# A change to a kernel

A Trainium2 kernel in raw Bass. Each change is traced through the code before it is run; then its result is given, and at the end why.

## The inputs

From the reference program:

~~~python
kernel_name = 'mk_hybrid_d1_jaxref_r8_fc5d6f'
~~~

The reference program's inputs, by name, type and shape:

~~~text
L0_attn_a_x: float32 [1, 2048, 128]
L0_attn_a_adaptive_scale: float32 [16]
L0_attn_a_Wq: float32 [1024, 128]
L0_attn_a_bq: float32 [1024]
L0_attn_a_Wk: float32 [1024, 128]
L0_attn_a_bk: float32 [1024]
L0_attn_a_Wv: float32 [1024, 128]
L0_attn_a_bv: float32 [1024]
L0_attn_a_Wo: float32 [128, 1024]
L0_attn_a_bo: float32 [128]
L0_attn_a_gamma: float32 [128]
L0_attn_a_beta: float32 [128]
L0_attn_b_w_aq: float32 [128, 8, 128]
L0_attn_b_w_ak: float32 [128, 8, 128]
L0_attn_b_w_av: float32 [128, 8, 128]
L0_attn_b_w_ao: float32 [8, 128, 128]
L0_ffn_W1: float32 [128, 512]
L0_ffn_b1: float32 [512]
L0_ffn_W2: float32 [512, 128]
L0_ffn_b2: float32 [128]
~~~

## The kernel

This version passes the check below. Parts that the changes do not touch are left out, as marked.

~~~python
from contextlib import ExitStack
import numpy as np
import concourse.bass as bass
from concourse import mybir
F32 = mybir.dt.float32
F32R = mybir.dt.float32r
F16 = mybir.dt.float16
I32 = mybir.dt.int32
ALU = mybir.AluOpType
ACT = mybir.ActivationFunctionType
X_AXIS = mybir.AxisListType.X
P = 128
T = 2048
D = 128
TILES = T // P
BLK = 512
BLOCKS = T // BLK
BT = BLK // P
EPS = 1e-5
HA, DA = 16, 64
SCALE_A = DA ** -0.5
ITER_A = HA // 2
UNITS_A = 2 * BLOCKS
STEPS_A = TILES // 2
G_A = UNITS_A * STEPS_A
SLOTS_A = 4
LAG_A = 3
# ... lines 28 to 33 left out
V1_AT = 2
V2_AT = V1_AT + DA
VCOL = V2_AT + DA
HB, DB = 8, 128
VB = DB + 1
ITER_B = HB // 2
UNITS_B = 2 * BLOCKS
# ... lines 41 to 47 stand in the diff
AUX = 2 * BT
def steps_b(qb):
    return BT * (qb + 1)
G_B = 2 * sum(steps_b(q) for q in range(BLOCKS))
def ring_items_a(ul, step, first, last):
    hs, qb = divmod(ul, BLOCKS)
    ahead, at = (1, 2 * step + 4) if step < 6 else (2, 2 * step - 12)
    items = []
    if not (last and ul + ahead >= UNITS_A):
        items += [("max", ahead, at), ("max", ahead, at + 1)]
    if step == 6 and not (last and ul + 1 == UNITS_A):
        items += [("rows", 1)]
    if ((ul - 1) % UNITS_A) // BLOCKS == 1 and not (first and ul == 0):
        items += [("turned",)] if step == 3 else [("output",)] if step == 7 else []
# ... lines 62 to 71 left out
def ring_items_b(ul, step, first, last):
# ... lines 73 to 86 left out
    if not (first and ul == 0):
        items += [("turned",)] if step == 2 else [("output",)] if step == 3 else []
# ... lines 89 to 97 left out
RING_A = count_items(ring_items_a, UNITS_A, lambda ul: STEPS_A)
RING_B = count_items(ring_items_b, UNITS_B, lambda ul: steps_b(ul % BLOCKS))
RING_A_LAST = count_items(ring_items_a, UNITS_A, lambda ul: STEPS_A, last=True)
assert RING_B % 2 == 0
LEAD_A = BLOCKS + 2 + 16 + 1 + 4
ROWS_LEAD = BLOCKS + 2 + 16
LEAD_B = 2 * BLOCKS + BLOCKS + (BT + 1) + (2 * BT + 1) + 1
SKIP = 2
END_A = LEAD_A - SKIP + (ITER_A - 1) * RING_A + RING_A_LAST + 2
def number_items_a():
    table, n = {}, LEAD_A
    for it in range(ITER_A):
        for ul in range(UNITS_A):
            for step in range(STEPS_A):
                items = ring_items_a(ul, step, it == 0, it == ITER_A - 1)
                table[(it * UNITS_A + ul) * STEPS_A + step] = [(n + i, item) for i, item in enumerate(items)]
                n += len(items)
# ... lines 115 to 120 stand in the diff
    return max(n for g in range((head - 1) * BLOCKS * STEPS_A, head * BLOCKS * STEPS_A)
               for n, item in ITEMS_A[g] if item[0] == "values")
def build(nc, x, adaptive_scale, Wq, bq, Wk, bk, Wv, bv, Wo, bo, gamma, beta,
          w_aq, w_ak, w_av, w_ao, W1, b1, W2, b2, rope_cos, rope_sin, out):
    ctx = ExitStack()
    with ctx:
        def sb(name, shape, dt=F32):
            return ctx.enter_context(nc.sbuf_tensor(name, shape, dt))
# ... lines 129 to 132 left out
        X = sb("X", [P, TILES, D])
        XN = sb("XN", [P, TILES, D])
        XNT = sb("XNT", [P, T])
# ... lines 136 to 158 left out
        SHARED = sb("SHARED", [P, max(HA * WCOL + HA + 8 * D + T, 2 * T + HB * D)])
        W1s = sb("W1s", [P, INTER])
        W2s = sb("W2s", [P, CH, D])
        ident = sb("ident", [P, P])
        rowmask = sb("rowmask", [AUX, BT, P])
        bo_b = sb("bo_b", [P, D])
        gamma_b = sb("gamma_b", [P, D])
        beta_b = sb("beta_b", [P, D])
        b2_b = sb("b2_b", [P, D])
        b1c = sb("b1c", [P, CH])
        eps = sb("eps", [P, 1])
        stats = sb("stats", [P, BT, 6])
# ... lines 171 to 176 stand in the diff
        rden = sb("rden", [P, BT])
        ones_f = sb("ones_f", [P, P])
        bv_col = sb("bv_col", [P, HA // 2])
        vsum = sb("vsum", [P, 1])
        vbound = sb("vbound", [P, 1])
        vexp = sb("vexp", [P, 1])
# ... lines 183 to 205 left out
        WoT = SHARED[:, wo_at:wo_at + 8 * D].rearrange("p (j c) -> p j c", c=D)
        A2 = SHARED[:, wo_at + 8 * D:wo_at + 8 * D + T].rearrange("p (t c) -> p t c", c=D)
        XH, XL = XNT[:, 0:T // 2].bitcast(F16), XNT[:, T // 2:T].bitcast(F16)
        COS = SHARED[:, 0:T]
        SIN = SHARED[:, T:2 * T]
        WAO = SHARED[:, 2 * T:2 * T + HB * D].rearrange("p (h c) -> p h c", c=D)
# ... lines 212 to 223 left out
        HID = [VP[:, :, :, :].rearrange("p a t c -> p (a t c)")[:, 0:2 * CH * BLK].bitcast(F32),
               PAB[:, 0:CH * BLK]]
        HID = [h.rearrange("p (j q) -> p j q", j=CH) for h in HID]
        mask_raw = F[:, 0, 0:2 * P].rearrange("p (a c) -> p a c", a=2)
        ST = [pb(f"ST{i}", [P, 2 * BLK]) for i in range(2)]
        RING = [pb(f"RING{i}", [P, BLK]) for i in range(2)]
# ... lines 230 to 235 stand in the diff
        x_in = [sem(f"x_in{b}") for b in range(BLOCKS)]
        w_in = sem("w_in")
        vw_in = sem("vw_in")
        c_in = sem("c_in")
        fw_in = sem("fw_in")
        consts = sem("consts")
# ... lines 242 to 244 left out
        var_ready = sem("var_ready")
        std_ready = sem("std_ready")
        rstd_ready = sem("rstd_ready")
        y_applied = sem("y_applied")
        y_ready = sem("y_ready")
        xn_ready = sem("xn_ready")
        xnt_put = sem("xnt_put")
        xnt_ready = sem("xnt_ready")
# ... lines 253 to 276 left out
        hid_put = sem("hid_put")
        hid_ready = sem("hid_ready")
# ... lines 279 to 283 left out
        def phase(n):
# ... lines 285 to 287 left out
            s.ring_taken = sem(f"ring_taken_{n}")
# ... lines 289 to 299 left out
        sa, sbb = phase("a"), phase("b")
        def wait(eng, s, value):
            if not isinstance(value, int) or value > 0:
                eng.wait_ge(s, value)
        def move_queries(eng, hs, blk):
            q = slice(blk * BLK, (blk + 1) * BLK)
            high, low = HS[:, blk, :], LS[:, blk, :]
            for dst, src in ((QL16[hs][0:DA, q], high[0:DA, :]), (QL16[hs][DA:P, q], low[0:DA, :]),
                             (QH16[hs][DA:P, q], high[0:DA, :])):
                eng.dma_start(dst, src).then_inc(parts_moved[blk], 16)
        def move_keys(eng, hs, blk):
            q = slice(blk * BLK, (blk + 1) * BLK)
            high, low = HS[:, blk, :], LS[:, blk, :]
            for dst, src in ((KH16[hs][0:DA, q], high[DA:P, :]), (KH16[hs][DA:P, q], high[DA:P, :]),
                             (KL16[hs][DA:P, q], low[DA:P, :])):
                eng.dma_start(dst, src).then_inc(parts_moved[blk], 16)
        block = ctx.enter_context(nc.Block())
        @block.sync
        def _(sp):
            xin = x[0].rearrange("(t p) c -> p t c", p=P)
            for b in range(BLOCKS):
                sp.dma_start(X[:, b * BT:(b + 1) * BT, :], xin[:, b * BT:(b + 1) * BT, :]).then_inc(x_in[b], 16)
# ... lines 322 to 330 left out
            for dst, src in ((bo_b, bo), (gamma_b, gamma), (beta_b, beta), (b2_b, b2)):
                sp.dma_start(dst[:, :], src.partition_broadcast(P)).then_inc(c_in, 16)
            sp.dma_start(b1c[:, :], b1.rearrange("(j p) -> p j", p=P), allow_slow_non_contiguous=True
                         ).then_inc(fw_in, 16)
            sp.dma_start(W1s[:, :], W1).then_inc(fw_in, 16)
            sp.dma_start(W2s[:, :, :], W2.rearrange("(j p) n -> p j n", p=P)).then_inc(fw_in, 16)
            wait(sp, wt_put, 8)
# ... lines 338 to 340 left out
            for blk in range(BLOCKS):
                sp.wait_ge(sa.ring_taken, blk + 1)
                move_queries(sp, 0, blk)
            for g in range(ITER_A * G_A):
                head = g // STEPS_A // BLOCKS
                for n, item in ITEMS_A[g]:
                    if item[0] == "project":
                        sp.wait_ge(sa.ring_taken, n + 1)
                        wait(sp, sa.scores, head * BLOCKS * STEPS_A)
                        move_keys(sp, (head + 1) % 2, item[1])
                        move_queries(sp, (head + 1) % 2, item[1])
            wait(sp, sa.ring_taken, END_A)
# ... lines 353 to 356 left out
            for b in range(BLOCKS):
                wait(sp, x_ready, BLOCKS + b + 1)
                sp.dma_start(oout[:, b * BT:(b + 1) * BT, :], X[:, b * BT:(b + 1) * BT, :]).then_inc(out_done, 16)
            wait(sp, out_done, 16 * BLOCKS)
        @block.gpsimd
        def _(pool):
            tick = [0]
            def link(ins):
                tick[0] += 1
                ins.then_inc(pchain, 1)
                pool.wait_ge(pchain, tick[0])
            link(pool.memset(ident[:, :], 0.0))
            pool.affine_select(out=ident[:, :], in_=ident[:, :], compare_op=ALU.not_equal, fill=1.0, base=0,
                               pattern=[[-1, P]], channel_multiplier=1).then_inc(consts, 1)
            link(pool.memset(mask_raw, 0.0))
# ... lines 372 to 375 left out
            link(pool.memset(rowmask[:, :, :], 0.0))
            for half in range(2):
                ins = pool.affine_select(out=rowmask[:, :, :], in_=rowmask[:, :, :], compare_op=ALU.not_equal,
                                         fill=1.0, base=-half * BT, pattern=[[-1, BT], [0, P]],
                                         channel_multiplier=1)
                if half == 0:
                    link(ins)
            ins.then_inc(consts, 1)
            for i in range(2):
                pool.memset(QH16[i][0:DA, :], 0.0)
                link(pool.memset(KL16[i][0:DA, :], 0.0))
# ... lines 387 to 389 left out
            for i in range(4):
                pool.wait_ge(wh_ready, i + 1)
                pool.tensor_tensor(WL[:, i * 4:i * 4 + 4, 0:P], w_scaled[:, i * 4:i * 4 + 4, :],
                                   WH[:, i * 4:i * 4 + 4, 0:P], ALU.subtract).then_inc(wl_ready, 1)
            pool.wait_ge(vw_in, 48)
            pool.wait_ge(vscale_ready, 2)
            pool.wait_ge(qk_summed, 2)
            pool.tensor_tensor(bv_wide, bv_col[:, :].unsqueeze(2).broadcast_to((P, 8, P)),
                               vup[:, 0:1].unsqueeze(2).broadcast_to((P, 8, P)), ALU.mult).then_inc(bv_ready, 1)
            def p_low(step, g):
                pool.wait_ge(sa.exps, g + 1)
                wait(pool, sa.pv, g - SLOTS_A + 1)
# ... lines 402 to 407 stand in the diff
                               ALU.add).then_inc(xbo, 1)
            pool.tensor_tensor(X[:, :, :], X[:, :, :], beta_b[:, :].unsqueeze(1).broadcast_to((P, TILES, D)),
                               ALU.add).then_inc(xbo, 1)
# ... lines 411 to 421 stand in the diff
                    "p z a c -> p (z a c)"))
                pool.tensor_copy(WST[:, par, 2 * DB:3 * DB], WVB[:, bass.ds(head, 1), :].rearrange(
                    "p z c -> p (z c)")).then_inc(sbb.wst_ready, 1)
            stage_b(0, 0)
            def rope_sum_b(j, item):
                pool.wait_ge(sbb.ring_taken, item + 1)
                s = j % 2
                pool.tensor_tensor(F[:, s, :], F[:, s, :], SWAP[:, s, :], ALU.add).then_inc(sbb.rope_summed, 1)
            def low_b(hs, j, index):
# ... lines 431 to 433 left out
                pool.tensor_tensor(low[hs][:, q], F[:, j % 2, :], high[hs][:, q].bitcast(F32),
                                   ALU.subtract).then_inc(sbb.operands_ready, 1)
# ... lines 436 to 460 left out
        def _(act):
            def deviations(n):
                act.wait_ge(var_ready, n + 1)
                slot = n % SLOTS_LN
                act.activation(std[:, slot, :], meanvar[:, slot, :, 1], ACT.Sqrt, bias=eps[:, :]
                               ).then_inc(std_ready, 1)
            def transposed_block(n, bank):
                act.wait_ge(xnt_put, n + 1)
                b = n % BLOCKS
                act.activation(XNT[:, b * BLK:(b + 1) * BLK], bank, ACT.Copy).then_inc(xnt_ready, 1)
            act.wait_ge(const_r, 1)
            for b in range(BLOCKS):
                deviations(b)
            act.wait_ge(w_in, 80)
            for half in range(2):
                act.activation(PAB[:, half * 8 * P:(half + 1) * 8 * P].rearrange("p (h c) -> p h c", c=P),
                               wqk_raw[:, half * 8:half * 8 + 8, :], ACT.Square, scale=16.0).then_inc(squared, 1)
# ... lines 478 to 480 left out
            def high_block(b):
                act.wait_ge(xnt_put, b + 1)
                act.activation(XH[:, b * BLK:(b + 1) * BLK], O[b % 2][:, :], ACT.Copy).then_inc(xh_ready, 1)
# ... lines 484 to 489 left out
            for b in range(2):
                high_block(2 + b)
                act.wait_ge(sa.ring_taken, b + 1)
                move_keys(act, 0, b)
            act.wait_ge(vscale_ready, 2)
            for i in range(2):
                act.wait_ge(wt_put, 4 + i + 1)
                act.activation(WH[:, i * 8:(i + 1) * 8, WV_AT:WCOL], QUARTER[i].rearrange("p (a c) -> p a c", c=DA),
                               ACT.Copy, scale=vup[:, 0:1]).then_inc(wv_high, 1)
            for b in range(2, BLOCKS):
                act.wait_ge(sa.ring_taken, b + 1)
                move_keys(act, 0, b)
            for i in range(2):
                act.wait_ge(wt_put, 6 + i + 1)
                act.activation(WoT[:, i * 4:i * 4 + 4, :], QUARTER[2 + i].rearrange("p (a c) -> p a c", c=P),
                               ACT.Copy, scale=vdown[:, 0:1]).then_inc(wt_act, 1)
            for g in range(ITER_A * G_A):
                u, step = divmod(g, STEPS_A)
                wait(act, p_low_ready, g - PR_SLOTS + 1)
# ... lines 509 to 512 left out
                wait(act, sa.pv, g - SLOTS_A + 1)
                act.activation(PA[:, step % SLOTS_A, :], ST[step % 2][:, :], ACT.Exp, scale=scale
                               ).then_inc(sa.exps, 1)
            def relus(r, b):
                for j in range(CH):
                    n = (r * BLOCKS + b) * CH + j
                    act.wait_ge(hid_put, n + 1)
# ... lines 520 to 538 stand in the diff
            def high_part_b(hs, j, index, scores_before):
                act.wait_ge(sbb.rope_summed, index + 1)
                wait(act, sbb.scores, scores_before)
                q = slice(j // 2 * BLK, (j // 2 + 1) * BLK)
                high = (QH, KH)[j % 2]
                act.activation(high[hs][:, q], F[:, j % 2, :], ACT.Copy).then_inc(sbb.high_ready, 1)
            for b in range(BLOCKS):
                transposed_block(2 * BLOCKS + b, O[0][:, :])
                if b + 2 < BLOCKS:
                    deviations(3 * BLOCKS + b + 2)
                for j in (2 * b, 2 * b + 1):
                    high_part_b(0, j, j, 0)
            def fill(parity, slot, c0):
                act.activation(SB[parity][:, c0:BLK], MB[:, slot, c0:BLK], ACT.Copy).then_inc(sbb.filled, 1)
            act.wait_ge(sbb.primed, 1)
            act.wait_ge(sbb.ring_taken, LEAD_B)
            for step in range(2):
                fill(step, 0, step * P)
            def exps_b(it, first=False, last=False):
# ... lines 558 to 560 left out
                for ul in range(UNITS_B):
# ... lines 562 to 564 left out
                    for step in range(n):
                        c0 = max(0, step - BT * qb) * P
                        act.wait_ge(sbb.scores, g + 1)
                        wait(act, sbb.pv, g - 1)
# ... lines 569 to 579 left out
                        elif spread is not None:
                            if step + 2 == n:
                                act.wait_ge(sbb.ring_taken, spread + 1)
# ... lines 583 to 593 left out
            for b in range(3):
                deviations(4 * BLOCKS + b)
            transposed_block(3 * BLOCKS, O[0][:, :])
            deviations(4 * BLOCKS + 3)
            for b in range(BLOCKS):
                if b + 1 < BLOCKS:
                    transposed_block(3 * BLOCKS + b + 1, O[0][:, :])
                relus(1, b)
        @block.vector
        def _(dve):
            tick = [0]
            def link(ins):
                ins.then_inc(chain, 1)
                tick[0] += 1
                dve.wait_ge(chain, tick[0])
            def statistics(n, b, src):
                for i in range(BT):
                    ins = dve.bn_stats(stats[:, i, :], src[:, b * BT + i, :])
                link(ins)
                for i in range(BT):
                    ins = dve.bn_aggr(meanvar[:, n % SLOTS_LN, i, :], stats[:, i, :])
# ... lines 615 to 627 stand in the diff
            dve.wait_ge(x_in[0], 16)
            statistics(0, 0, X)
            for b in range(BLOCKS):
                if b + 1 < BLOCKS:
                    dve.wait_ge(x_in[b + 1], 16)
                    dve.wait_ge(var_ready, b + 1)
                    statistics(b + 1, b + 1, X)
                normalise(b, b)
# ... lines 636 to 639 left out
            def bound_heads():
                dve.memset(qk_parts[:, :, :], 0.0)
                dve.wait_ge(w_in, 80)
                link(dve.tensor_scalar(score0[:, :], sraw, SCALE_A, None, ALU.mult))
                dve.wait_ge(bias_put, 1)
                dve.tensor_tensor(biases[0:DA, :], RING[1][0:DA, 0:HA], score0[0:DA, :], ALU.mult)
                link(dve.tensor_copy(biases[DA:P, :], RING[1][DA:P, 0:HA]))
                dve.scalar_tensor_tensor(bias_squares[:, :], biases[:, :], 2.0, biases[:, :], ALU.mult, ALU.mult)
                dve.wait_ge(squared, 2)
                link(dve.tensor_reduce(qk_sums[:, :], PAB[:, 0:HA * P].rearrange("p (h c) -> p h c", c=P), X_AXIS,
                                       ALU.add))
                for _ in range(2):
                    link(dve.tensor_tensor(qk_sums[0:DA, :], qk_sums[0:DA, :], score0[0:DA, :], ALU.mult))
                dve.tensor_tensor(qk_parts[0:DA, 0, :], qk_sums[0:DA, :], bias_squares[0:DA, :], ALU.add
                                  ).then_inc(qk_summed, 1)
                dve.tensor_tensor(qk_parts[DA:P, 1, :], qk_sums[DA:P, :], bias_squares[DA:P, :], ALU.add
                                  ).then_inc(qk_summed, 1)
            def scale_heads():
                dve.wait_ge(qk_total_put, 1)
                total = RING[0][:, 2 * HA:4 * HA].rearrange("p (a h) -> p a h", a=2)
                link(dve.tensor_scalar(qk_bound[:, :, :], total, 4.0, 1e35, ALU.max, ALU.min))
                link(dve.tensor_scalar(qk_exp[:, :, :].bitcast(I32), qk_bound[:, :, :].bitcast(I32), 1, 0x7F800000,
                                       ALU.arith_shift_right, ALU.bitwise_and))
                dve.tensor_scalar(qk_up[:, :, :].bitcast(I32), qk_exp[:, :, :].bitcast(I32), -1.0,
                                  float(204 << 23), ALU.mult, ALU.add)
                link(dve.tensor_scalar(qk_down[:, :, :].bitcast(I32), qk_exp[:, :, :].bitcast(I32), 1.0,
                                       float(50 << 23), ALU.mult, ALU.add))
                dve.tensor_tensor(qk_table[:, :, 0], qk_up[:, 0, :], score0[:, :], ALU.mult)
                link(dve.tensor_copy(qk_table[:, :, 1], qk_up[:, 1, :]))
                dve.tensor_tensor(exp_scale[:, :], qk_down[:, 0, :], qk_down[:, 1, :], ALU.mult)
                dve.scalar_tensor_tensor(lifts[:, :], qk_up[:, 0, :], LIFT / ROW_UNIT, qk_up[:, 1, :], ALU.mult,
                                         ALU.mult)
                dve.tensor_tensor(QKB[0:DA, :], biases[0:DA, :], qk_up[0:DA, 0, :], ALU.mult)
                link(dve.tensor_tensor(QKB[DA:P, :], biases[DA:P, :], qk_up[DA:P, 1, :], ALU.mult))
            bound_heads()
            dve.wait_ge(squared, 3)
            dve.tensor_reduce(vsum[:, :], PR[:, 0, :], X_AXIS, ALU.add).then_inc(vsum_ready, 1)
            def power_of_two():
# ... lines 678 to 681 left out
                dve.tensor_scalar(vup[:, :].bitcast(I32), vexp[:, :].bitcast(I32), -1.0, float(204 << 23),
                                  ALU.mult, ALU.add).then_inc(vscale_ready, 1)
                dve.tensor_scalar(vdown[:, :].bitcast(I32), vexp[:, :].bitcast(I32), 1.0, float(50 << 23),
                                  ALU.mult, ALU.add).then_inc(vscale_ready, 1)
            def low_block(b):
                dve.wait_ge(xh_ready, b + 1)
                q = slice(b * BLK, (b + 1) * BLK)
                dve.tensor_tensor(XL[:, q], O[b % 2][:, :], XH[:, q], ALU.subtract).then_inc(xnt_ready, 1)
            scale_heads()
            for i in range(4):
                dve.wait_ge(wt_put, i + 1)
                dve.tensor_tensor(w_scaled[:, i * 4:i * 4 + 4, :].rearrange("p h (a c) -> p h a c", c=DA),
                                  QUARTER[i].rearrange("p (h a c) -> p h a c", a=2, c=DA),
                                  qk_table[:, i * 4:i * 4 + 4, :].unsqueeze(3).broadcast_to((P, 4, 2, DA)),
                                  ALU.mult).then_inc(wt_dve, 1)
            power_of_two()
            def take_projected_a(head, blk, bank, item):
                dve.wait_ge(sa.ring_put, item + 1)
                wait(dve, parts_moved[blk], head * MOVES * 16)
                bias = QKB[:, head:head + 1]
                link(dve.tensor_scalar(HS[:, blk, :], bank[:, :], bias, None, ALU.add))
                dve.scalar_tensor_tensor(LS[:, blk, :], bank[:, :], bias, HS[:, blk, :],
                                         ALU.add, ALU.subtract).then_inc(sa.ring_taken, 1)
            def take_values_a(hs, half, bank, item):
# ... lines 706 to 709 left out
                dve.tensor_tensor(vp[:, :, V2_AT:VCOL], vf, vp[:, :, V1_AT:V2_AT], ALU.subtract
                                  ).then_inc(sa.ring_taken, 1)
            def take_max(s, bank, item, qt, c, width, chunks, last):
                dve.wait_ge(s.ring_put, item + 1)
                dve.reduce_max(maxes[:, qt, c:c + 1], bank[:, 0:width], X_AXIS).then_inc(s.ring_taken, 1)
                if last:
                    dve.wait_ge(s.ring_taken, item + 1)
                    link(dve.tensor_reduce(negmax[:, :], maxes[:, :, 0:chunks], X_AXIS, ALU.max, negate=True))
                    link(dve.tensor_copy(negparts[:, 0:BT].bitcast(F32R), negmax[:, :]))
                    dve.tensor_tensor(negparts[:, BT:AUX], negmax[:, :], negparts[:, 0:BT],
                                      ALU.subtract).then_inc(s.max_ready, 1)
            def take_max_a(bank, item, i, head):
                dve.wait_ge(sa.ring_put, item + 1)
                dve.reduce_max(maxes[:, i // BLOCKS, i % BLOCKS:i % BLOCKS + 1], bank[:, :], X_AXIS
                               ).then_inc(sa.ring_taken, 1)
                if i == 15:
                    dve.wait_ge(sa.ring_taken, item + 1)
                    link(dve.tensor_reduce(negmax[:, :], maxes[:, :, :], X_AXIS, ALU.max, negate=True))
                    dve.tensor_scalar(negparts[:, 0:BT], negmax[:, :], 1.0 / ROW_UNIT, lifts[:, head:head + 1],
                                      ALU.mult, ALU.add).then_inc(sa.max_ready, 1)
            def take_rows(s, bank, item, dst):
# ... lines 731 to 733 left out
                dve.tensor_tensor(dst.rearrange("p (a c) -> p a c", c=P), rows, rowmask[0:count, :, :],
                                  ALU.mult).then_inc(s.ring_taken, 1)
            def take_turned(s, bank, item):
                dve.wait_ge(s.ring_put, item + 1)
                dve.tensor_copy(AT[:, :], bank[:, :]).then_inc(s.ring_taken, 1)
            def take_output(s, bank, item, acc, qb):
                dve.wait_ge(s.ring_put, item + 1)
                a = acc[:, qb * BT:(qb + 1) * BT, :]
                dve.tensor_tensor(a, a, bank[:, :].rearrange("p (a c) -> p a c", c=D),
                                  ALU.add).then_inc(s.ring_taken, 1)
            def normalise_a(ul, units_done):
                hs, qb = divmod(ul, BLOCKS)
                dve.wait_ge(sa.pv, units_done * STEPS_A)
                o = O[0][:, 0:BT * V2_AT].rearrange("p (q c) -> p q c", c=V2_AT)
                link(dve.reciprocal(rden[:, :], o[:, :, 0]))
                dve.tensor_tensor(A2[:, qb * BT:(qb + 1) * BT, hs * DA:(hs + 1) * DA], o[:, :, V1_AT:V2_AT],
                                  rden[:, :].unsqueeze(2).broadcast_to((P, BT, DA)), ALU.mult
                                  ).then_inc(a2_ready, 1)
            low_block(0)
            low_block(1)
            for blk in range(2):
                take_projected_a(0, blk, RING3[blk % 3], blk)
                low_block(2 + blk)
            for blk in range(2, BLOCKS):
                take_projected_a(0, blk, RING3[blk % 3], blk)
            for i in range(2):
                dve.wait_ge(wv_high, i + 1)
                dve.scalar_tensor_tensor(WL[:, i * 8:(i + 1) * 8, WV_AT:WCOL],
                                         QUARTER[i].rearrange("p (a c) -> p a c", c=DA), vup[:, 0:1],
                                         WH[:, i * 8:(i + 1) * 8, WV_AT:WCOL], ALU.mult, ALU.subtract
                                         ).then_inc(wv_ready, 1)
            for half in range(2):
                take_values_a(0, half, RING3[(BLOCKS + half) % 3], BLOCKS + half)
            dve.wait_ge(c_in, 64)
            dve.wait_ge(bo_put, 1)
            dve.tensor_tensor(bo_b[:, :], bo_b[:, :], QUARTER[2][:, 0:D], ALU.add).then_inc(bo_ready, 1)
            dve.wait_ge(consts, 4)
            for i in range(16):
                n = BLOCKS + 2 + i
                take_max_a(RING3[n % 3], n, i, 0)
            take_rows(sa, RING3[ROWS_LEAD % 3], ROWS_LEAD, QH16[0][0:BT, 0:BLK])
            for i in range(4):
                n = ROWS_LEAD + 1 + i
                take_max_a(RING3[n % 3], n, i, 0)
            dve.wait_ge(xbo, 2)
            for g in range(ITER_A * G_A):
                u, step = divmod(g, STEPS_A)
                head, qb = divmod(u, BLOCKS)
                if step == LAG_A and u:
                    normalise_a((u - 1) % UNITS_A, u)
                for n, item in ITEMS_A[g]:
                    bank = RING3[n % 3]
# ... lines 786 to 789 left out
                        take_rows(sa, bank, n, QH16[nhead % 2][0:BT, nqb * BLK:(nqb + 1) * BLK])
                    elif item[0] == "project":
                        take_projected_a(head + 1, item[1], bank, n)
                    elif item[0] == "values":
                        take_values_a((head + 1) % 2, item[1], bank, n)
                    elif item[0] == "turned":
# ... lines 796 to 826 stand in the diff
            normalise_settled(7)
            def take_ffn(r, b):
                dve.wait_ge(ffn_put, r * BLOCKS + b + 1)
                a = X[:, b * BT:(b + 1) * BT, :]
                link(dve.tensor_tensor(a, a, O[1][:, :].rearrange("p (a c) -> p a c", c=D), ALU.add))
                dve.tensor_tensor(a, a, b2_b[:, :].unsqueeze(1).broadcast_to((P, BT, D)), ALU.add
                                  ).then_inc(x_ready, 1)
            def take_projected_b(j, bank, item, index):
                dve.wait_ge(sbb.ring_put, item + 1)
                wait(dve, sbb.operands_ready, index - 1)
                s, r = j % 2, bank
                q = slice(j // 2 * BLK, (j // 2 + 1) * BLK)
                half = DB // 2
                dve.tensor_tensor(F[:, s, :], r[:, :], COS[:, q], ALU.mult)
                dve.tensor_tensor(SWAP[0:half, s, :], r[half:P, :], SIN[0:half, q], ALU.mult)
                dve.tensor_tensor(SWAP[half:P, s, :], r[0:half, :], SIN[half:P, q], ALU.mult
                                  ).then_inc(sbb.ring_taken, 1)
            def normalise_b(ul, steps_done):
# ... lines 845 to 848 left out
                link(dve.reciprocal(rden[:, 3:4], fourth[:, DB:VB]))
                dve.tensor_tensor(AB[:, 0:3, :], o[:, :, 0:DB], rden[:, 0:3].unsqueeze(2).broadcast_to((P, 3, DB)),
                                  ALU.mult)
                dve.tensor_scalar(AB[:, 3, :], fourth[:, 0:DB], rden[:, 3:4], None, ALU.mult
                                  ).then_inc(sbb.o_taken, 1)
            def take_values_b(hs, part, bank, item):
                dve.wait_ge(sbb.ring_put, item + 1)
                dve.tensor_copy(VBS[:, hs, part * BT:(part + 1) * BT, 0:DB],
                                bank[:, :].rearrange("p (t c) -> p t c", c=DB)).then_inc(sbb.ring_taken, 1)
            for b in range(BLOCKS):
                take_ffn(0, b)
                dve.wait_ge(x_ready, b + 1)
                dve.wait_ge(var_ready, 3 * BLOCKS + b)
                statistics(3 * BLOCKS + b, b, X)
                if b == 2:
                    dve.wait_ge(bweights, 16 * 6)
                if b >= 2:
                    for j in (2 * b - 4, 2 * b - 3):
                        take_projected_b(j, RING[j % 2], j, j)
                if b != 1:
                    for i in ((0,), (), (1, 2), (3,))[b]:
                        normalise(3 * BLOCKS + i, i)
# ... lines 871 to 883 left out
            def take_spread(slot, bank, item, steps_before):
                dve.wait_ge(sbb.ring_put, item + 1)
                wait(dve, sbb.filled, steps_before)
                dve.tensor_copy(MB[:, slot, :], bank[:, :]).then_inc(sbb.ring_taken, 1)
# ... lines 888 to 926 left out
            def last_ln(b):
                dve.wait_ge(var_ready, 4 * BLOCKS + b)
                statistics(4 * BLOCKS + b, b, X)
            dve.wait_ge(sbb.ring_taken, n)
# ... lines 931 to 938 left out
            dve.wait_ge(sbb.ring_taken, n + 2)
# ... lines 940 to 945 left out
        def _(pe):
            def turn_block(n, b, bank):
                for i in range(BT):
                    ins = pe.transpose(bank[:, i * P:(i + 1) * P], XN[:, b * BT + i, :], ident[:, :])
                ins.then_inc(xnt_put, 1)
# ... lines 951 to 953 left out
            for i in range(8):
                if i == 4:
                    for b in range(2):
                        pe.wait_ge(xn_ready, b + 1)
# ... lines 958 to 970 left out
                src = (wqk_raw, wqk_raw, wqk_raw, wqk_raw, wv_raw, wv_raw, wo_raw, wo_raw)[i]
# ... lines 972 to 975 left out
            def claim(s, item):
                wait(pe, s.ring_taken, item - 1)
            def claim_a(item):
                wait(pe, sa.ring_taken, item - RINGS_A + 1)
# ... lines 980 to 1008 left out
            def rows_a(item, unit):
                claim_a(item)
                pe.wait_ge(sa.max_ready, unit + 1)
                pe.transpose(RING3[item % 3][0:BT, 0:P], negparts[:, 0:BT], ident[:, :]).then_inc(sa.ring_put, 1)
# ... lines 1013 to 1022 left out
            def output(s, bank, item, w, adjacent=True):
                claim(s, item)
                if adjacent:
                    pe.wait_ge(s.ring_taken, item)
# ... lines 1027 to 1030 left out
            for blk in range(2):
                pe.wait_ge(xnt_ready, blk + 1)
                project_a(blk, blk, 0)
                pe.wait_ge(xn_ready, 2 + blk + 1)
                turn_block(2 + blk, 2 + blk, O[blk])
            pe.wait_ge(xnt_ready, BLOCKS)
# ... lines 1037 to 1052 left out
            def pv_a(g, j):
                u, step = divmod(g, STEPS_A)
                if j == 0:
                    pe.wait_ge(p_low_ready, g + 1)
                m = 2 * step + j
                v = VP[:, (u // BLOCKS) % 2, m, :]
                if m == 0:
                    wait(pe, a2_ready, u)
                for qt in range(BT):
                    at = j * BLK + qt * P
                    high, low = PA[:, step % SLOTS_A, at:at + P], PB[:, step % SLOTS_A, at:at + P]
                    o = O[0][:, qt * V2_AT:(qt + 1) * V2_AT]
                    pe.matmul(o, high, v[:, 0:V2_AT], start=(m == 0 and qt == 0), stop=False, skip_group_check=True)
                    pe.matmul(o[:, V1_AT:V2_AT], high, v[:, V2_AT:VCOL], start=False, stop=False,
                              skip_group_check=True)
                    ins = pe.matmul(o, low, v[:, 0:V2_AT], start=False, stop=(m == TILES - 1),
                                    skip_group_check=True)
                if j == 1:
                    ins.then_inc(sa.pv, 1)
            def output_a(item, turned_item, pair):
                claim_a(item)
                pe.wait_ge(sa.ring_taken, turned_item + 1)
                for i in range(BT):
                    ins = pe.matmul(RING3[item % 3][:, i * D:(i + 1) * D], AT[:, i * P:(i + 1) * P], WoT[:, pair, :],
                                    start=True, stop=True)
                ins.then_inc(sa.ring_put, 1)
            def turned_a(item, qb, units_done):
                claim_a(item)
                pe.wait_ge(a2_ready, units_done)
                for i in range(BT):
                    ins = pe.transpose(RING3[item % 3][:, i * P:(i + 1) * P], A2[:, qb * BT + i, :], ident[:, :])
                ins.then_inc(sa.ring_put, 1)
            rows_item, turned_item = ROWS_LEAD, None
            def ring_item_a(n, item, u):
# ... lines 1087 to 1097 left out
                elif item[0] == "turned":
                    turned_a(n, (qb - 1) % BLOCKS, u)
                    turned_item = n
                else:
                    output_a(n, turned_item, (u - 1) // UNITS_A)
            for g in range(ITER_A * G_A):
                u, step = divmod(g, STEPS_A)
# ... lines 1105 to 1107 left out
                if step == 0:
                    pe.wait_ge(sa.ring_taken, rows_item + 1)
                wait(pe, sa.exps, g - 1)
# ... lines 1111 to 1119 left out
                items = ITEMS_A[g]
# ... lines 1121 to 1123 left out
                if g >= LAG_A:
                    if step == LAG_A and qb == 0:
                        pe.wait_ge(sa.ring_taken, last_values_item(head) + 1)
                    pv_a(g - LAG_A, 0)
                    for n, item in items[before:before + 1]:
                        ring_item_a(n, item, u)
                    pv_a(g - LAG_A, 1)
# ... lines 1131 to 1152 stand in the diff
                for i in range(BT):
                    for j in range(CH):
                        ins = pe.matmul(O[1][:, i * D:(i + 1) * D], HID[b % 2][:, j, i * P:(i + 1) * P],
# ... lines 1156 to 1170 stand in the diff
                pe.wait_ge(sbb.wst_ready, head + 1)
                blk = j // 2
                pe.matmul(bank[:, :], WST[:, hs, (j % 2) * DB:(j % 2 + 1) * DB], XNT[:, blk * BLK:(blk + 1) * BLK],
                          start=True, stop=True).then_inc(sbb.ring_put, 1)
            def values_b(hs, part, bank, item, head):
                claim(sbb, item)
                for t in range(BT):
                    m = part * BT + t
                    ins = pe.matmul(bank[:, t * DB:(t + 1) * DB], XNT[:, m * P:(m + 1) * P],
# ... lines 1180 to 1191 left out
            turn_x(8)
            ffn_out(0, 2)
            for b in range(BLOCKS):
                pe.wait_ge(xnt_ready, 2 * BLOCKS + b + 1)
                for j in (2 * b, 2 * b + 1):
                    project_b(0, j, RING[j % 2], j, 0)
                if b == 0:
                    ffn_out(0, 3)
                if b + 1 < BLOCKS:
                    turn_x(9 + b)
# ... lines 1202 to 1212 left out
            def spread(slot, bank, item):
                claim(sbb, item)
                pe.wait_ge(sbb.ring_taken, item)
                pe.matmul(bank[:, :], ones_r[:, :], MROW[:, slot, :], start=True, stop=True
# ... lines 1217 to 1233 left out
            def body_b(it, first=False, last=False):
                k = SKIP if first else 0
                g = it * G_B
                for ul in range(UNITS_B):
# ... lines 1238 to 1240 left out
                    for step in range(steps_b(qb)):
# ... lines 1242 to 1257 left out
                        place = 0
# ... lines 1259 to 1284 left out
                        if not (first and ul == 0 and step == 0):
                            pul = ul if step else (ul - 1) % UNITS_B
                            pstep = step - 1 if step else steps_b(pul % BLOCKS) - 1
                            if step == 1:
                                wait(pe, sbb.o_taken, u - 1)
# ... lines 1290 to 1304 left out
            pe.wait_ge(sbb.ring_taken, n + 2)
# ... lines 1306 to 1317 left out
def rope_tables():
    half = DB // 2
# ... lines 1320 to 1341 left out
~~~

## The check

Each version is built for the chip and then run in the instruction-level simulator with its race detector on. The run must end, and the outputs must be finite and agree with the reference within bounds. A version can fail by a data race, a semaphore race, a deadlock, NaN or inf, wrong values, a read of memory that it has not written, or a refusal by the build. The simulator fills memory that was never written with NaN and refuses most reads of bytes that still belong to an earlier tile.

## Change 1, to the kernel above

~~~diff
--- before.py
+++ after.py
@@ -41,7 +41,8 @@
 MASKED = -1e30
 INTER = 512
 CH = INTER // P
-SETTLE = [("y", 0), ("y", 1), ("y", 2), ("x", 0), ("x", 1), ("y", 3), ("x", 2), ("x", 3)]
+SETTLE = [("y", 0), ("y", 1), ("x", 0), ("x", 1), ("y", 2), ("x", 2), ("y", 3), ("x", 3)]
+SETTLED_EARLY = 4
 SLOTS_LN = 8
 LIFT = float(np.log(2.0 ** 8))
 ROW_UNIT = 2.0 ** 15
@@ -115,6 +116,11 @@
     assert n == END_A - 2
     return table
 ITEMS_A = number_items_a()
+def last_output_item(b):
+    return max(n for g in range((ITER_A - 1) * G_A, ITER_A * G_A) if g % G_A // STEPS_A == BLOCKS + 1 + b
+               for n, item in ITEMS_A[g] if item[0] == "output")
+def roots_before(n):
+    return n if n < BLOCKS else n - SETTLED_EARLY
 def last_values_item(head):
     if head == 0:
         return BLOCKS + 1
@@ -171,6 +177,7 @@
         meanvar = sb("meanvar", [P, SLOTS_LN, BT, 2])
         std = sb("std", [P, SLOTS_LN, BT])
         rstd = sb("rstd", [P, SLOTS_LN, BT])
+        step_ln = sb("step_ln", [P, BT])
         maxes = sb("maxes", [P, BT, BLOCKS])
         negmax = sb("negmax", [P, BT])
         negparts = sb("negparts", [P, AUX])
@@ -230,6 +237,7 @@
         OO = pb("OO", [P, 2 * BLK])
         O = [OO[:, 0:BLK], OO[:, BLK:2 * BLK]]
         RING3 = [RING[0], RING[1], O[1]]
+        spare_a = RING3[END_A % 3][:, :]
         QUARTER = [ST[i // 2][:, (i % 2) * BLK:(i % 2 + 1) * BLK] for i in range(4)]
         SB = [QUARTER[0], QUARTER[1]]
         OB = [(O[0], QUARTER[2]), (O[1], QUARTER[3])]
@@ -402,6 +410,11 @@
                 s = step % SLOTS_A
                 pool.tensor_tensor(PB[:, s, :], PRA[g % PR_SLOTS], PA[:, s, :], ALU.subtract
                                    ).then_inc(p_low_ready, 1)
+            def apply_gamma(b):
+                pool.wait_ge(y_applied, b + 1)
+                y = XN[:, b * BT:(b + 1) * BT, :]
+                pool.tensor_tensor(y, y, gamma_b[:, :].unsqueeze(1).broadcast_to((P, BT, D)), ALU.mult
+                                   ).then_inc(y_ready, 1)
             pool.wait_ge(bo_ready, 1)
             pool.wait_ge(xnt_put, BLOCKS)
             pool.tensor_tensor(XN[:, :, :], XN[:, :, :], bo_b[:, :].unsqueeze(1).broadcast_to((P, TILES, D)),
@@ -411,11 +424,12 @@
             for g in range(ITER_A * G_A):
                 u, step = divmod(g, STEPS_A)
                 p_low(step, g)
-            for b in range(BLOCKS):
-                pool.wait_ge(y_applied, b + 1)
-                y = XN[:, b * BT:(b + 1) * BT, :]
-                pool.tensor_tensor(y, y, gamma_b[:, :].unsqueeze(1).broadcast_to((P, BT, D)), ALU.mult
-                                   ).then_inc(y_ready, 1)
+                if (u, step) == (ITER_A * UNITS_A - 2, 7):
+                    apply_gamma(0)
+                if (u, step) == (ITER_A * UNITS_A - 1, 2):
+                    apply_gamma(1)
+            for b in range(2, BLOCKS):
+                apply_gamma(b)
             pool.wait_ge(bweights, 16 * 6)
             def stage_b(par, head):
                 pool.tensor_copy(WST[:, par, 0:2 * DB], WQKB[:, bass.ds(head, 1), :, :].rearrange(
@@ -520,19 +534,18 @@
                     wait(act, ffn_put, r * BLOCKS + b - 1)
                     act.activation(HID[b % 2][:, j, :], QUARTER[j], ACT.Relu, bias=b1c[:, j:j + 1]
                                    ).then_inc(hid_ready, 1)
-            for i in range(5):
-                deviations(BLOCKS + i)
-            transposed_block(BLOCKS, O[0][:, :])
-            for i in range(5, 7):
-                deviations(BLOCKS + i)
-            transposed_block(BLOCKS + 1, O[0][:, :])
+            act.wait_ge(fw_in, 48)
+            transposed_block(BLOCKS, spare_a)
+            deviations(BLOCKS + 4)
+            transposed_block(BLOCKS + 1, spare_a)
+            relus(0, 0)
+            deviations(BLOCKS + 5)
+            deviations(BLOCKS + 6)
+            relus(0, 1)
+            transposed_block(BLOCKS + 2, O[0][:, :])
+            relus(0, 2)
             deviations(BLOCKS + 7)
-            act.wait_ge(fw_in, 48)
-            relus(0, 0)
-            transposed_block(BLOCKS + 2, O[0][:, :])
-            relus(0, 1)
             transposed_block(BLOCKS + 3, O[0][:, :])
-            relus(0, 2)
             deviations(3 * BLOCKS)
             relus(0, 3)
             deviations(3 * BLOCKS + 1)
@@ -615,13 +628,51 @@
                 ins.then_inc(var_ready, 1)
             def normalise(n, b, src=X, signal=xn_ready):
                 slot = n % SLOTS_LN
-                dve.wait_ge(std_ready, n + 1)
+                dve.wait_ge(std_ready, roots_before(n) + 1)
                 dve.reciprocal(rstd[:, slot, :], std[:, slot, :]).then_inc(rstd_ready, 1)
                 dve.wait_ge(rstd_ready, n + 1)
                 for i in range(BT):
                     ins = dve.tensor_scalar(XN[:, b * BT + i, :], src[:, b * BT + i, :], meanvar[:, slot, i, 0:1],
                                             rstd[:, slot, i:i + 1], ALU.subtract, ALU.mult)
                 ins.then_inc(signal, 1)
+            def normalise_here(n, b, src, signal):
+                slot = n % SLOTS_LN
+                var, root, half = meanvar[:, slot, :, 1], rstd[:, slot, :], std[:, slot, :]
+                dve.wait_ge(var_ready, n + 1)
+                link(dve.tensor_scalar(half, var, EPS, None, ALU.add))
+                link(dve.tensor_scalar(step_ln[:, :].bitcast(I32), half.bitcast(I32), 1, None, ALU.arith_shift_right))
+                link(dve.tensor_scalar(root.bitcast(I32), step_ln[:, :].bitcast(I32), -1.0, float(0x5F3759DF), ALU.mult,
+                                       ALU.add))
+                for turn in range(3):
+                    link(dve.scalar_tensor_tensor(step_ln[:, :], root, -0.5, root, ALU.mult, ALU.mult))
+                    link(dve.tensor_tensor(step_ln[:, :], step_ln[:, :], half, ALU.mult))
+                    ins = dve.scalar_tensor_tensor(root, step_ln[:, :], 1.5, root, ALU.add, ALU.mult)
+                    if turn < 2:
+                        link(ins)
+                ins.then_inc(rstd_ready, 1)
+                dve.wait_ge(rstd_ready, n + 1)
+                for i in range(BT):
+                    ins = dve.tensor_scalar(XN[:, b * BT + i, :], src[:, b * BT + i, :], meanvar[:, slot, i, 0:1],
+                                            rstd[:, slot, i:i + 1], ALU.subtract, ALU.mult)
+                ins.then_inc(signal, 1)
+            def settle(*places):
+                for i in places:
+                    what, b = SETTLE[i]
+                    if what == "x":
+                        a = X[:, b * BT:(b + 1) * BT, :]
+                        dve.wait_ge(y_ready, b + 1)
+                        link(dve.tensor_tensor(a, a, XN[:, b * BT:(b + 1) * BT, :], ALU.add))
+                    else:
+                        dve.wait_ge(sa.ring_taken, END_A if b == 3 else last_output_item(b) + 1)
+                    dve.wait_ge(var_ready, BLOCKS + i)
+                    statistics(BLOCKS + i, b, X if what == "x" else XN)
+            def normalise_settled(i):
+                what, b = SETTLE[i]
+                src, signal = (XN, y_applied) if what == "y" else (X, xn_ready)
+                if i < SETTLED_EARLY:
+                    normalise_here(BLOCKS + i, b, src, signal)
+                else:
+                    normalise(BLOCKS + i, b, src, signal)
             dve.memset(eps[:, :], EPS)
             dve.memset(ones_f[:, :], 1.0)
             dve.memset(ones_r[:, :].bitcast(F32), 1.0).then_inc(const_r, 1)
@@ -796,31 +847,16 @@
                         take_turned(sa, bank, n)
                     else:
                         take_output(sa, bank, n, XN, (qb - 1) % BLOCKS)
-            def settle(*places):
-                for i in places:
-                    what, b = SETTLE[i]
-                    if what == "x":
-                        a = X[:, b * BT:(b + 1) * BT, :]
-                        dve.wait_ge(y_ready, b + 1)
-                        link(dve.tensor_tensor(a, a, XN[:, b * BT:(b + 1) * BT, :], ALU.add))
-                    else:
-                        dve.wait_ge(sa.ring_taken, END_A if b == 3 else END_A - 2)
-                    dve.wait_ge(var_ready, BLOCKS + i)
-                    statistics(BLOCKS + i, b, X if what == "x" else XN)
-            def normalise_settled(i):
-                what, b = SETTLE[i]
-                normalise(BLOCKS + i, b, *((XN, y_applied) if what == "y" else (X, xn_ready)))
-            settle(0, 1, 2)
-            for i in range(3):
-                normalise_settled(i)
-            settle(3)
+                place = g - (ITER_A * G_A - STEPS_A - 2)
+                if 0 <= place < 2 * SETTLED_EARLY:
+                    (normalise_settled if place % 2 else settle)(place // 2)
+            settle(4)
+            normalise_settled(4)
             normalise_a(UNITS_A - 1, ITER_A * UNITS_A)
-            normalise_settled(3)
-            settle(4)
             take_turned(sa, RING3[(END_A - 2) % 3], END_A - 2)
-            normalise_settled(4)
+            settle(5)
             take_output(sa, RING3[(END_A - 1) % 3], END_A - 1, XN, BLOCKS - 1)
-            settle(5, 6)
+            settle(6)
             normalise_settled(5)
             normalise_settled(6)
             settle(7)
@@ -1131,22 +1167,18 @@
                     before += 1
                 for n, item in items[before:]:
                     ring_item_a(n, item, u)
-            for g in range(ITER_A * G_A - LAG_A, ITER_A * G_A):
-                for j in range(2):
-                    pv_a(g, j)
-            turned_a(END_A - 2, BLOCKS - 1, ITER_A * UNITS_A)
-            output_a(END_A - 1, END_A - 2, ITER_A - 1)
-            pe.wait_ge(sa.ring_taken, END_A)
+            def hidden_part(r, b, j):
+                pe.wait_ge(xnt_ready, (1 if r == 0 else 3) * BLOCKS + b + 1)
+                wait(pe, hid_ready, (r * BLOCKS + b - 1) * CH + j + 1)
+                pe.matmul(QUARTER[j], W1s[:, j * P:(j + 1) * P], XNT[:, b * BLK:(b + 1) * BLK], start=True,
+                          stop=True).then_inc(hid_put, 1)
             def hidden(r, b):
-                pe.wait_ge(xnt_ready, (1 if r == 0 else 3) * BLOCKS + b + 1)
                 for j in range(CH):
-                    wait(pe, hid_ready, (r * BLOCKS + b - 1) * CH + j + 1)
-                    pe.matmul(QUARTER[j], W1s[:, j * P:(j + 1) * P], XNT[:, b * BLK:(b + 1) * BLK], start=True,
-                              stop=True).then_inc(hid_put, 1)
-            def turn_x(n):
+                    hidden_part(r, b, j)
+            def turn_x(n, bank=O[0]):
                 pe.wait_ge(xn_ready, n + 1)
                 wait(pe, xnt_ready, n)
-                turn_block(n, n % BLOCKS, O[0])
+                turn_block(n, n % BLOCKS, bank)
             def ffn_out(r, b):
                 wait(pe, x_ready, r * BLOCKS + b)
                 pe.wait_ge(hid_ready, (r * BLOCKS + b + 1) * CH)
@@ -1156,15 +1188,25 @@
                                         W2s[:, j, :], start=(j == 0), stop=(j == CH - 1))
                 ins.then_inc(ffn_put, 1)
             pe.wait_ge(fw_in, 48)
-            turn_x(4)
-            turn_x(5)
-            hidden(0, 0)
+            pe.wait_ge(sa.ring_taken, END_A - 2)
+            for k in range(LAG_A):
+                for j in range(2):
+                    pv_a(ITER_A * G_A - LAG_A + k, j)
+                if k < 2:
+                    turn_x(4 + k, spare_a)
+            hidden_part(0, 0, 0)
+            turned_a(END_A - 2, BLOCKS - 1, ITER_A * UNITS_A)
+            hidden_part(0, 0, 1)
+            output_a(END_A - 1, END_A - 2, ITER_A - 1)
+            hidden_part(0, 0, 2)
+            hidden_part(0, 0, 3)
+            hidden(0, 1)
+            pe.wait_ge(sa.ring_taken, END_A)
+            ffn_out(0, 0)
             turn_x(6)
-            hidden(0, 1)
-            ffn_out(0, 0)
+            ffn_out(0, 1)
+            hidden(0, 2)
             turn_x(7)
-            hidden(0, 2)
-            ffn_out(0, 1)
             hidden(0, 3)
             def project_b(hs, j, bank, item, head):
                 claim(sbb, item)
~~~

### Trace

1. The diff, in order.
- `SETTLE` is reordered to y0, y1, x0, x1, y2, x2, y3, x3, and `SETTLED_EARLY = 4` is new.
- `last_output_item(b)` and `roots_before(n)` are new index helpers for `sa.ring_taken` and `std_ready`.
- `step_ln` is a new [P, 4] fp32 SBUF tensor, 16 bytes per partition.
- `spare_a = RING3[END_A % 3]` is a new name for a PSUM bank.
- Pool: `apply_gamma(0)` and `apply_gamma(1)` move into the `p_low` loop.
- ACT: the order of `deviations`, `transposed_block` and `relus(0, ·)` changes.
- DVE: `normalise` waits by `roots_before`; `normalise_here` computes the inverse root on DVE; settles 0 to 3 move inside the attention loop.
- PE: the tail is reordered, with `turn_x(4)` and `turn_x(5)` on the spare bank, `hidden_part` interleaved, and the `ffn_out` and `hidden` calls exchanged.

2. The in-loop trips. The loop has 8·64 = 512 steps, so `place = g - 502`.
- g=502 (u=62, step 6): settle(0), y0.
- g=503: normalise 0. g=504: settle(1), y1. g=505: normalise 1.
- g=506: settle(2), x0. g=507: normalise 2. g=508: settle(3), x1. g=509: normalise 3.
Could y0 be read before its last attention output lands? `last_output_item(0)` is in unit 5 of the last iteration at step 7, taken by DVE before g=502. Block 1 comes from unit 6, step 7, which is g=503, before settle(1) at g=504. Block 2 comes at g=511, before settle(4). Each is waited for through `sa.ring_taken`, so the data is final.

3. Can Pool block the loop? `apply_gamma(0)` follows p_low(503) and needs `y_applied` 1, which DVE posts at g=503 without ACT. DVE at 503 needs PE's items of step 503; PE's PV work there is step 500, whose `p_low` precedes the gamma. `apply_gamma(1)` follows p_low(506) and needs `y_applied` 2, from g=505. DVE waits `y_ready` 1 at g=506 and 2 at g=508. By then PE has already supplied DVE's items of steps 503 and 507, so p_low(503) and p_low(506) have their scores. No cycle closes here.

4. `normalise_here`. `half` is written from `var` plus EPS after `dve.wait_ge(var_ready, n + 1)`. `step_ln` and `root` are each written before being read, and each dependent pair is split by `link`, which waits on `chain`. The Trainium skill's vector engine page warns that the DRAIN does not make a same-engine read-after-write safe; these waits supply that order. The last turn posts `rstd_ready`, waited at n+1: 5 for n=4, after four earlier increments. The int32 seed passes through fp32 and loses low bits, but three Newton turns follow. All operands are SBUF.

5. The spare bank. Its last user is item END_A−3, because END_A−2 and END_A−1 take the other two ring banks. `pe.wait_ge(sa.ring_taken, END_A - 2)` covers END_A−3. `turn_x(5, spare_a)` waits `xnt_ready` 5, posted by ACT's copy of the first turn. If the spare is `O[1]`, `ffn_out(0, 0)` waits `hid_ready` 4, and relus(0, 0) follows ACT's second copy. The bank is ordered.

6. The start of the tail.
- PE runs pv 509, turn 4, pv 510, turn 5, pv 511, then hidden_part 0.
- ACT posts `xnt_ready` 5, `deviations(8)`, `xnt_ready` 6, then relus(0, 0).
- `deviations(8)` needs `var_ready` 9 from settle(4), which needs only the g=511 output.
- DVE's normalise(8) waits `std_ready` at 8−4+1 = 5, which `deviations(8)` posts after the original four.
- `normalise_a` needs `sa.pv` 512, and PE reaches it.
- HID[0] overlays VP, but relus(0, 0) waits `hid_put` 1, which comes after pv 511 on PE.
This segment advances.

7. The middle of the tail. PE issues turned_a, hidden_part 1, output_a, parts 2 and 3, then hidden(0, 1). DVE takes both last ring items and finishes settle(5) and settle(6). ACT does relus(0, 0), then `deviations(9)` and `deviations(10)`, bringing `std_ready` to 7. normalise(9) needs 6 and normalise(10) needs 7. That gives `xn_ready` 7 and `y_applied` 4. Pool posts `y_ready` 4, and settle(7) posts `var_ready` 12.

8. What comes next on DVE? `normalise_settled(7)` has i=7, not below 4, so it calls `normalise(11, 3, X, xn_ready)`. That executes `dve.wait_ge(std_ready, roots_before(n) + 1)` with 11−4+1 = 8. Only seven `deviations` have run, so the eighth must be `deviations(BLOCKS + 7)`. In the code, `take_ffn(0, 0)` follows this call on DVE.

9. Where is that eighth increment on ACT? The new order is `relus(0, 1)`, `transposed_block(BLOCKS + 2, O[0][:, :])`, `relus(0, 2)`, `deviations(BLOCKS + 7)`. relus(0, 2) starts with n = 8 and `act.wait_ge(hid_put, n + 1)`, so it needs `hid_put` 9. That is the first matmul of hidden(0, 2); hidden(0, 0) and hidden(0, 1) make only 8.

10. Where is hidden(0, 2) on PE? The new order is `ffn_out(0, 0)`, `turn_x(6)`, `ffn_out(0, 1)`, `hidden(0, 2)`. `ffn_out(0, 1)` begins with `wait(pe, x_ready, r * BLOCKS + b)`, that is `x_ready` ≥ 1; the helper emits any positive value. `x_ready` is posted by the last instruction of `take_ffn`, and SP's output wait `BLOCKS + b + 1` agrees with four increments per FFN round. The first one comes from `take_ffn(0, 0)`.

11. Could another increment break this? `std_ready` is printed only in `deviations`, `hid_put` only in `hidden_part`, and `x_ready` only in `take_ffn`. The remaining calls that could post them come later on their own queues. So:
- DVE: normalise(11) waits for ACT's `deviations(11)`.
- ACT: relus(0, 2), ahead of it, waits for PE's hidden(0, 2).
- PE: ffn_out(0, 1), ahead of that, waits for DVE's take_ffn(0, 0).
- DVE: take_ffn(0, 0) is behind normalise(11).
The cycle closes. The passing order avoided it twice: `deviations(BLOCKS + 7)` preceded every relu, and hidden(0, 2) preceded ffn_out(0, 1).

12. Weighing. The early settles, the spare bank, the inverse root and the first half of the tail are ordered. The waits of steps 8 to 10 form a three-engine cycle independent of timing, reached after settle(7). No race or bad read was found before it. The forecast is a run that stops with DVE at `std_ready` 8, ACT at `hid_put` 9 and PE at `x_ready` 1.

Verdict before the run: it deadlocks (chance of passing: 3 in 100).

### Result

The version deadlocked.

~~~text
DeadlockException: Deadlock detected!
simulate(): machine quiescent with 24 timeline(s) still parked — deadlock:
  core 0 I-10638: parked on SemWait { wait: SyncWait { sync_type: semaphore, id: 113, ant_name: Some("std_ready"), wait_mode: sem_ge_imm, wait_value: Some(8), wait_reg: None }, receive_overhead_ns: 7 }
  core 0 I-2173: parked on SemWait { wait: SyncWait { sync_type: semaphore, id: 167, ant_name: Some("ring_taken_b"), wait_mode: sem_ge_imm, wait_value: Some(1), wait_reg: None }, receive_overhead_ns: 35 }
[cut]
~~~

## Trying a fix

Steps 8 to 11 found this: I-10638, parked on `std_ready` 8, is DVE's `normalise(11)`. The eighth increment sits behind `relus(0, 2)` on ACT. Only that order is wrong, so `deviations(BLOCKS + 7)` moves ahead of it. The `ring_taken_b` 1 waiter needs the later attention phase.

~~~diff
--- before.py
+++ after.py
@@ -544,6 +544,6 @@
             relus(0, 1)
             transposed_block(BLOCKS + 2, O[0][:, :])
+            deviations(BLOCKS + 7)
             relus(0, 2)
-            deviations(BLOCKS + 7)
             transposed_block(BLOCKS + 3, O[0][:, :])
             deviations(3 * BLOCKS)
~~~

`deviations(11)` needs `var_ready` 12 from settle(7), which needs only `std_ready` 7 and Pool's fourth gamma, and neither needs block 2's relus. DVE then reaches `take_ffn(0, 0)`, `x_ready` 1 frees `ffn_out(0, 1)`, and hidden(0, 2) feeds `relus(0, 2)`. No count changes, and `normalise(12)` still finds `std_ready` 9. The remaining risk is a race or a wrong value that the stop hid, in the early roots, the spare bank or left-out lines. Chance of passing: 85 in 100.

The patched version passed the check.

The run confirms that the swap on ACT ends the stall and that no second fault shows in the simulator; the patched version was not run on a chip. It cures the fault. `relus(0, 2)` now stands behind the root of x3, but it gains no new dependence: its `hid_put` 9 already comes behind `x_ready` 1 on PE, and that behind `normalise(11)` on DVE, which needs this root. "Only that order is wrong" is too strong: issuing `hidden(0, 2)` before `ffn_out(0, 1)` on PE would, by the printed waits, also break the cycle. "needs only" omits the last two ring items, which PE supplies.

## Why change 1 failed

The rule that decides the case comes from the code: each engine's queue is taken in order, so waits that form a cycle across queues can never be met, whatever the timing.

A chip would hang too; the Trainium skill's hang-debugging page names unsatisfiable semaphore waits as a cause.

The trace in hindsight. The forecast of a deadlock was right, and steps 8 to 11 decided it. The printed messages show DVE's park at `std_ready` 8; the parks of ACT and PE in the cycle are read from the code. Step 3's claim that the scores had already been supplied rests partly on left-out PE and ACT lines. The park on DVE's last settled normalise shows that DVE passed the early settles and gammas, which settles that doubt for progress. The trace named no second fault, and the patched version's pass shows none.

To carry over. When work is reordered on several engines' queues, trace each wait to its increment and check what stands before that increment on its own queue, until the chain ends in something that can run, or comes back to a wait already traced or to an instruction behind one on its queue. Coming back to the same engine ahead of that wait is not a cycle.
